# Normalisation prologue: six batches of x in flight, two of them staged in the adjacency buffer, with the engines' prologue order rearranged

A Trainium2 kernel in raw Bass, reviewed for correctness before it was run.

## The reference

~~~python
import numpy as np
import jax
import jax.numpy as jnp
def _softmax(x, axis=-1):
    return jax.nn.softmax(x, axis=axis)
def _gelu(x):
    return jax.nn.gelu(x, approximate=True)
def _silu(x):
    return jax.nn.silu(x)
def _sigmoid(x):
    return jax.nn.sigmoid(x)
def _layernorm(x, axis=-1, eps=1e-5):
    m = jnp.mean(x, axis=axis, keepdims=True)
    v = jnp.var(x, axis=axis, keepdims=True)
    return (x - m) / jnp.sqrt(v + eps)
def _scatter_add(tgt, idx, src, axis=0):
    return tgt.at[idx].add(src)
def _segment_sum(src, seg, n):
    return jax.ops.segment_sum(src, seg, n)
kernel_name = 'mk_adj_preln_d1_adj_256_0c8b20'
def setup_inputs(seed: int = 0):
    np.random.seed(seed)
    _w = jnp.asarray
    def _rec_inputs():
        import jax
        import jax.numpy as jnp
        _gk = jax.random.key(seed)
        x = -0.0002928 + 1 * jax.random.normal(jax.random.fold_in(_gk, 1), (8192, 256), jnp.float32)
        _a = jax.random.bernoulli(jax.random.fold_in(_gk, 2), 0.00195312, (8192, 8192))
        adj = _a.astype(jnp.int32)
        return x, adj
    x, adj = _rec_inputs()
    def _L0_gnn_setup():
        import jax, jax.numpy as jnp
        import numpy as np
        N = 16384
        F_IN = 256
        F_OUT = 256
        key = jax.random.key(seed)
        k1, k2, k3 = jax.random.split(key, 3)
        x = jax.random.normal(k1, (N, F_IN), dtype=jnp.float32)
        adj = jax.random.randint(k2, (N, N), 0, 2, dtype=jnp.int32)
        stdv = np.sqrt(6.0 / (2 * F_IN + F_OUT)).astype(np.float32)
        weight = jax.random.uniform(k3, (2 * F_IN, F_OUT), dtype=jnp.float32, minval=-stdv, maxval=stdv)
        bias = jnp.zeros((F_OUT,), dtype=jnp.float32)
        return {'x': x, 'adj': adj, 'weight': weight, 'bias': bias}
    _L0_gnn_all = _L0_gnn_setup()
    _L0_gnn_in = {k: v for k, v in _L0_gnn_all.items() if k in ('weight', 'bias', )}
    del _L0_gnn_all
    return {
        "x": x,
        "adj": adj,
        "L0_gnn_weight": _L0_gnn_in["weight"],
        "L0_gnn_bias": _L0_gnn_in["bias"],
    }
def reference(x, adj, L0_gnn_weight, L0_gnn_bias):
    import jax
    import jax.numpy as jnp
    def _L0_gnn_ref(x, adj, weight, bias):
        import jax, jax.numpy as jnp
        import numpy as np
        N = 16384
        F_IN = 256
        F_OUT = 256
        a = adj.astype(x.dtype)
        deg = jnp.sum(a, axis=1, keepdims=True)
        x1 = a @ x / deg
        n_x = jnp.concatenate([x1, x], axis=1)
        return n_x @ weight + bias
    h = jnp.maximum(_layernorm(x, axis=-1), 0.0)
    x = x + _L0_gnn_ref(h, adj, L0_gnn_weight, L0_gnn_bias)
    return x
_drawn_inputs = setup_inputs
def setup_inputs(seed=0):
    import zlib
    import numpy as np
    out = dict(_drawn_inputs(seed))
    spreads = {'L0_gnn_bias': (0.0, 0.1)}
    factors = {}
    for name, (base, spread) in spreads.items():
        noise = np.random.default_rng([zlib.crc32(name.encode()), seed]).standard_normal(out[name].shape)
        drawn = base * np.exp(spread * noise) if base else spread * noise
        out[name] = jnp.asarray(drawn.astype(out[name].dtype))
    for name, factor in factors.items():
        out[name] = (out[name] * factor).astype(out[name].dtype)
    return out
~~~

## The kernel before

This version passed the check below.

~~~python
import concourse.bass as bass
from concourse import mybir
from contextlib import ExitStack
def graph_layer_kernel(nc: bass.Bass, x: bass.AP, adj: bass.AP, weight: bass.AP, bias: bass.AP, out: bass.AP):
    fp32, fp16 = mybir.dt.float32, mybir.dt.float16
    i32, u32 = mybir.dt.int32, mybir.dt.uint32
    ALU = mybir.AluOpType
    ACT = mybir.ActivationFunctionType
    P = 128
    N, F = x.shape
    FO = weight.shape[1]
    Q = 4
    K = P // Q
    NT = N // P
    PAIRS = NT // 2
    C = N // Q
    FC = F // P
    SCALE = 2.0 ** 11
    EPS = 1e-5
    XB = 8
    NB = NT // XB
    NX = 4
    WITH = [[], [0, 1], [2], [3], [4, 5], [6], [7], []]
    assert Q == 4 and F == 256 and FO == 256 and F * SCALE ** 2 < 65504 ** 2 and len(WITH) == NB
    adj_v = adj.rearrange("(g t k e) (q c) -> t e q k g c", g=Q, k=K, e=2, q=Q)
    x_v = x.rearrange("(g t k e) f -> t e g k f", g=Q, k=K, e=2)
    out_v = out.rearrange("(g t k e) f -> t e g k f", g=Q, k=K, e=2)
    xb_v = x.rearrange("(g b t k e) f -> b g k t (e f)", g=Q, b=NB, k=K, e=2)
    ctx = ExitStack()
    with ctx:
        def sb(name, shape, dt):
            return ctx.enter_context(nc.sbuf_tensor(name, shape, dt))
        def ps(name, shape, dt):
            return ctx.enter_context(nc.psum_tensor(name, shape, dt))
        def sem(name):
            return ctx.enter_context(nc.semaphore(name))
        hparts = sb("hparts", [P, NT, 2 * F], fp16)
        stage = sb("stage", [P, 2, 2, 2, C], i32)
        cast = sb("cast", [P, 2, C], fp16)
        adjT = sb("adjT", [P, 2, PAIRS, Q, K], u32)
        work = sb("work", [P, NX * XB * F], fp32)
        xb = work[:, 0:NX * XB * F].rearrange("p (n t f) -> p n t f", n=NX, t=XB)
        o = 0
        xt = work[:, o:o + 2 * F].rearrange("p (n f) -> p n f", n=2)
        res = work[:, o + 2 * F:o + 4 * F].rearrange("p (n f) -> p n f", n=2)
        agg = work[:, o + 4 * F:o + 6 * F].rearrange("p (n f) -> p n f", n=2)
        tsb = work[:, o + 6 * F:o + 10 * F].rearrange("p (n c m) -> p n c m", n=2, c=2 * FC)
        low = work[:, o + 10 * F:o + 11 * F]
        wsb = sb("wsb", [P, 2 * FC, FO], fp32)
        biasb = sb("biasb", [P, FO], fp32)
        ident = sb("ident", [P, P], fp32)
        ident_s = sb("ident_s", [P, P], fp16)
        fold = sb("fold", [P, P], fp32)
        gmask = sb("gmask", [P, Q], fp32)
        rowsum = sb("rowsum", [P, 2, Q], fp32)
        degq = sb("degq", [P, Q], fp32)
        deg = sb("deg", [P, 1], fp32)
        rdeg = sb("rdeg", [P, 2], fp32)
        stats = sb("stats", [P, 2, XB, 6], fp32)
        mv = sb("mv", [P, 2, XB, 2], fp32)
        var = sb("var", [P, 2, XB], fp32)
        mneg = sb("mneg", [P, 2, XB], fp32)
        std = sb("std", [P, 2, XB], fp32)
        r0 = sb("r0", [P, 2, XB], fp32)
        r1 = sb("r1", [P, 2, XB], fp32)
        rs = sb("rs", [P, 2, XB], fp32)
        nb = sb("nb", [P, 2, XB], fp32)
        p_agg = [ps(f"p_agg{i}", [P, 2 * F], fp32) for i in range(2)]
        p_t = [ps(f"p_t{i}", [P, 2 * FC, P], fp32) for i in range(2)]
        p_out = [ps(f"p_out{i}", [P, 512], fp32) for i in range(2)]
        p_deg = ps("p_deg", [P, 512], fp32)
        adj16 = adjT[:, :, :, :, :].bitcast(fp16).rearrange("p s t g (k e) -> p s t (g k) e", e=2)
        cast32 = cast[:, :, :].bitcast(u32)
        x_in = [sem(f"x_in{i}") for i in range(NX)]
        w_in = sem("w_in")
        staged = [[sem(f"staged{e}{h}") for h in range(2)] for e in range(2)]
        consts = sem("consts")
        cstep = sem("cstep")
        stats_v = sem("stats_v")
        std_ready = sem("std_ready")
        recip_ready = sem("recip_ready")
        norm_ready = sem("norm_ready")
        relu_done = sem("relu_done")
        high_done = sem("high_done")
        h_ready = sem("h_ready")
        cast_done = sem("cast_done")
        group_done = sem("group_done")
        deg_done = sem("deg_done")
        deg_read = sem("deg_read")
        deg_sum = sem("deg_sum")
        rdeg_ready = sem("rdeg_ready")
        agg_done = sem("agg_done")
        low_ready = sem("low_ready")
        agg_ready = sem("agg_ready")
        t_done = sem("t_done")
        t_ready = sem("t_ready")
        out_done = sem("out_done")
        fin_done = sem("fin_done")
        xt_in = [sem(f"xt_in{e}") for e in range(2)]
        xt_ready = sem("xt_ready")
        sent = [sem(f"sent{e}") for e in range(2)]
        last_sent = sem("last_sent")
        vstep = sem("vstep")
        def after(eng, s, v):
            if not isinstance(v, int) or v > 0:
                eng.wait_ge(s, v)
        block = ctx.enter_context(nc.Block())
        @block.sync
        def _(sp):
            def load_x(b):
                if b >= NX:
                    sp.wait_ge(h_ready, b - NX + 1)
                for g in (0, 2, 1, 3):
                    sp.dma_start(xb[K * g:K * g + K, b % NX].rearrange("p (t e) f -> p t (e f)", e=2),
                                 xb_v[b, g]).then_inc(x_in[b % NX], 16)
            def load_adj(t, e, h):
                for q in (0, 2, 1, 3):
                    sp.dma_start(stage[K * q:K * q + K, e, h, :, :],
                                 adj_v[t, e, q, :, 2 * h:2 * h + 2, :]).then_inc(staged[e][h], 16)
            def load_adj_pair(t):
                for e in range(2):
                    for h in range(2):
                        after(sp, cast_done, t * 8 + (4 * e + 2 * h + 2 - 8))
                        load_adj(t, e, h)
            def load_xt_pair(t):
                for e in range(2):
                    after(sp, fin_done, t * 2 + (e - 1))
                    for g in range(Q):
                        sp.dma_start(xt[K * g:K * g + K, e, :], x_v[t, e, g]).then_inc(xt_in[e], 16)
            load_x(0)
            load_x(1)
            load_x(2)
            sp.dma_start(wsb[:, :, :], weight.rearrange("(c p) f -> p c f", p=P)).then_inc(w_in, 16)
            sp.dma_start(biasb[:, :], bias.rearrange("(a f) -> a f", a=1).broadcast_to([P, FO])).then_inc(w_in, 16)
            load_adj(0, 0, 0)
            load_x(3)
            load_adj(0, 0, 1)
            load_x(4)
            load_adj(0, 1, 0)
            load_x(5)
            load_adj(0, 1, 1)
            load_x(6)
            load_x(7)
            load_adj_pair(1)
            sp.wait_ge(h_ready, NB)
            load_xt_pair(0)
            with sp.Fori(2, PAIRS) as t:
                load_adj_pair(t)
                load_xt_pair(t - 1)
            load_xt_pair(PAIRS - 1)
            for e in range(2):
                sp.wait_ge(fin_done, NT - 1 + e)
                for g in range(Q):
                    sp.dma_start(out_v[PAIRS - 1, e, g], res[K * g:K * g + K, e, :]).then_inc(last_sent, 16)
            sp.wait_ge(last_sent, 2 * 16 * Q)
        @block.gpsimd
        def _(pool):
            made = [0]
            def step(ins):
                made[0] += 1
                ins.then_inc(cstep, 1)
                pool.wait_ge(cstep, made[0])
            step(pool.memset(ident[:, :], 0.0))
            step(pool.memset(ident_s[:, :], 0.0))
            step(pool.memset(fold[:, :], 0.0))
            step(pool.memset(gmask[:, :], 0.0))
            for m, fill, d in [(ident, 1.0, 0), (ident_s, 1.0 / SCALE, 0)] + \
                    [(fold, 1.0, d) for d in range(1 - Q, Q)]:
                step(pool.affine_select(out=m[:, :], in_=m[:, :], compare_op=ALU.not_equal, fill=fill,
                                        base=-K * d, pattern=[[-1, P]], channel_multiplier=1))
            for g in range(Q):
                last = pool.memset(gmask[K * g:K * g + K, g:g + 1], SCALE)
            last.then_inc(consts, 1)
            def norm_scale(b):
                s = b % 2
                pool.wait_ge(recip_ready, b + 1)
                if b >= 2:
                    pool.wait_ge(relu_done, b - 1)
                step(pool.tensor_tensor(r1[:, s], r0[:, s], r0[:, s], ALU.mult))
                step(pool.tensor_tensor(r1[:, s], r1[:, s], var[:, s], ALU.mult))
                step(pool.tensor_scalar(r1[:, s], r1[:, s], -0.5 * SCALE, 1.5 * SCALE, ALU.mult, ALU.add))
                step(pool.tensor_tensor(rs[:, s], r1[:, s], r0[:, s], ALU.mult))
                pool.tensor_tensor(nb[:, s], mneg[:, s], rs[:, s], ALU.mult).then_inc(norm_ready, 1)
            def low_part(b):
                pool.wait_ge(high_done, b + 1)
                hp = hparts[:, XB * b:XB * b + XB, :]
                pool.tensor_tensor(hp[:, :, F:2 * F], xb[:, b % NX], hp[:, :, 0:F],
                                   ALU.subtract).then_inc(h_ready, 1)
            norm_scale(0)
            for b in range(NB):
                if b + 1 < NB:
                    norm_scale(b + 1)
                low_part(b)
            pool.wait_ge(w_in, 32)
            def add_bias(t, e):
                pool.wait_ge(xt_in[e], t * (16 * Q) + 16 * Q)
                pool.tensor_tensor(xt[:, e, :], xt[:, e, :], biasb[:, :], ALU.add).then_inc(xt_ready, 1)
            def send(t, e):
                pool.wait_ge(fin_done, t * 2 + (e + 1))
                for g in range(Q):
                    pool.dma_start(out_v[t, e, g], res[K * g:K * g + K, e, :]).then_inc(sent[e], 16)
            add_bias(0, 0)
            add_bias(0, 1)
            with pool.Fori(1, PAIRS) as t:
                for e in range(2):
                    send(t - 1, e)
                    add_bias(t, e)
            for e in range(2):
                pool.wait_ge(sent[e], 16 * Q * (PAIRS - 1))
        @block.scalar
        def _(act):
            def sqrt_var(b):
                act.wait_ge(stats_v, b + 1)
                nc.scalar.activation(std[:, b % 2], var[:, b % 2], ACT.Sqrt).then_inc(std_ready, 1)
            def relu(b, part):
                act.wait_ge(norm_ready, b + 1)
                for i in part:
                    last = nc.scalar.activation(xb[:, b % NX, i], xb[:, b % NX, i], ACT.Relu,
                                                bias=nb[:, b % 2, i:i + 1], scale=rs[:, b % 2, i:i + 1])
                if part[-1] == XB - 1:
                    last.then_inc(relu_done, 1)
            def cast_group(t, e, g):
                if g % 2 == 0:
                    act.wait_ge(staged[e][g // 2], t * (16 * Q) + 16 * Q)
                after(act, group_done, t * 8 + (4 * e + g - 1))
                if g == 0:
                    after(act, deg_done, t * 2 + (e - 1))
                nc.scalar.activation(cast[:, g % 2], stage[:, e, g // 2, g % 2], ACT.Copy,
                                     accum_out=rowsum[:, e, g:g + 1]).then_inc(cast_done, 1)
            def scale_low(t, e):
                act.wait_ge(agg_done, t * 2 + (e + 1))
                act.wait_ge(rdeg_ready, t * 2 + (e + 1))
                after(act, agg_ready, t * 2 + e)
                nc.scalar.activation(low, p_agg[e][:, F:2 * F], ACT.Copy,
                                     scale=rdeg[:, e:e + 1]).then_inc(low_ready, 1)
            def copy_t(t, e):
                act.wait_ge(t_done, t * 2 + (e + 1))
                after(act, out_done, t * 2 + (e - 1))
                nc.scalar.activation(tsb[:, e], p_t[e][:, :, :], ACT.Copy).then_inc(t_ready, 1)
            def tile(t, e):
                cast_group(t, e, 0)
                cast_group(t, e, 1)
                scale_low(t - 1, e)
                cast_group(t, e, 2)
                cast_group(t, e, 3)
                copy_t(t - 1, e)
            sqrt_var(0)
            for b in range(NB):
                relu(b, range(XB // 2))
                if b + 1 < NB:
                    sqrt_var(b + 1)
                relu(b, range(XB // 2, XB))
                for i in WITH[b]:
                    cast_group(0, i // Q, i % Q)
            tile(1, 0)
            tile(1, 1)
            with act.Fori(2, PAIRS) as t:
                tile(t, 0)
                tile(t, 1)
            for e in range(2):
                scale_low(PAIRS - 1, e)
                copy_t(PAIRS - 1, e)
        @block.vector
        def _(dve):
            steps = [0]
            def step(ins):
                steps[0] += 1
                ins.then_inc(vstep, 1)
                dve.wait_ge(vstep, steps[0])
            def norm_stats(b):
                dve.wait_ge(x_in[b % NX], (b // NX + 1) * 16 * Q)
                s = b % 2
                for i in range(XB):
                    last = nc.vector.bn_stats(stats[:, s, i], xb[:, b % NX, i])
                step(last)
                for i in range(XB):
                    last = nc.vector.bn_aggr(mv[:, s, i], stats[:, s, i])
                step(last)
                nc.vector.tensor_scalar(var[:, s], mv[:, s, :, 1], EPS, None, ALU.add).then_inc(stats_v, 1)
                step(nc.vector.tensor_scalar(mneg[:, s], mv[:, s, :, 0], -1.0, None, ALU.mult))
            def recip_std(b):
                dve.wait_ge(std_ready, b + 1)
                nc.vector.reciprocal(r0[:, b % 2], std[:, b % 2]).then_inc(recip_ready, 1)
            def high_part(b):
                dve.wait_ge(relu_done, b + 1)
                nc.vector.tensor_copy(hparts[:, XB * b:XB * b + XB, 0:F], xb[:, b % NX]).then_inc(high_done, 1)
            def transpose_group(t, e, g):
                dve.wait_ge(cast_done, t * 8 + (4 * e + g + 1))
                if g == 0:
                    after(dve, agg_done, t * 2 + (e - 1))
                nc.vector.transpose(adjT[:, e, :, g, :], cast32[:, g % 2].rearrange("p (t k) -> p t k", k=K))\
                  .then_inc(group_done, 1)
            def degree(t, e):
                dve.wait_ge(deg_done, t * 2 + (e + 1))
                nc.vector.tensor_tensor(degq[:, :], p_deg[:, 0:Q], gmask[:, :], ALU.mult).then_inc(deg_read, 1)
                dve.wait_ge(deg_read, t * 2 + (e + 1))
                nc.vector.reduce_sum(deg[:, :], degq[:, :], axis=mybir.AxisListType.X).then_inc(deg_sum, 1)
                dve.wait_ge(deg_sum, t * 2 + (e + 1))
                nc.vector.reciprocal(rdeg[:, e:e + 1], deg[:, :]).then_inc(rdeg_ready, 1)
            def scale_high(t, e):
                dve.wait_ge(low_ready, t * 2 + (e + 1))
                after(dve, t_done, t * 2 + (e - 1))
                nc.vector.scalar_tensor_tensor(out=agg[:, e], in0=p_agg[e][:, 0:F], scalar=rdeg[:, e:e + 1],
                                               in1=low, op0=ALU.mult, op1=ALU.add).then_inc(agg_ready, 1)
            def finish(t, e):
                dve.wait_ge(out_done, t * 2 + (e + 1))
                dve.wait_ge(xt_ready, t * 2 + (e + 1))
                after(dve, sent[e], t * (16 * Q))
                nc.vector.tensor_tensor(res[:, e], p_out[e][:, 0:FO], xt[:, e], ALU.add).then_inc(fin_done, 1)
            def tile(t, e, finishing=True):
                transpose_group(t, e, 0)
                scale_high(t - 1, e)
                transpose_group(t, e, 1)
                degree(t - 1 + e, 1 - e)
                transpose_group(t, e, 2)
                transpose_group(t, e, 3)
                if finishing:
                    finish(t - 2 + e, 1 - e)
            dve.wait_ge(consts, 1)
            norm_stats(0)
            recip_std(0)
            norm_stats(1)
            for b in range(NB):
                if b + 1 < NB:
                    recip_std(b + 1)
                high_part(b)
                for i in WITH[b]:
                    transpose_group(0, i // Q, i % Q)
                if b + 2 < NB:
                    norm_stats(b + 2)
            degree(0, 0)
            tile(1, 0, finishing=False)
            tile(1, 1)
            tile(2, 0)
            tile(2, 1)
            with dve.Fori(3, PAIRS) as t:
                tile(t, 0)
                tile(t, 1)
            T = PAIRS
            scale_high(T - 1, 0)
            degree(T - 1, 1)
            finish(T - 2, 1)
            scale_high(T - 1, 1)
            finish(T - 1, 0)
            finish(T - 1, 1)
        @block.tensor
        def _(pe):
            def products(e, tiles):
                for j in tiles:
                    last = nc.tensor.matmul(p_agg[e][:, :], adj16[:, e, j // 2, :, j % 2], hparts[:, j, :],
                                            start=(j == 0), stop=(j == NT - 1))
                if tiles[-1] == NT - 1:
                    last.then_inc(agg_done, 1)
            def degree(t, e):
                pe.wait_ge(cast_done, t * 8 + (4 * e + 4))
                after(pe, deg_read, t * 2 + e)
                nc.tensor.matmul(p_deg[:, 0:Q], fold[:, :], rowsum[:, e, :], start=True, stop=True)\
                  .then_inc(deg_done, 1)
            def transpose_h(t, e):
                after(pe, t_ready, t * 2 + (e - 1))
                for c in range(FC):
                    for part in range(2):
                        nc.tensor.matmul(p_t[e][:, FC + c, :],
                                         hparts[:, t * 2 + e, part * F + c * P:part * F + (c + 1) * P],
                                         ident_s[:, :], start=(part == 0), stop=(part == 1))
            def transpose_agg(t, e):
                pe.wait_ge(agg_ready, t * 2 + (e + 1))
                for c in range(FC):
                    last = nc.tensor.transpose(p_t[e][:, c, :], agg[:, e, c * P:(c + 1) * P], ident[:, :])
                last.then_inc(t_done, 1)
            def weigh(t, e):
                pe.wait_ge(t_ready, t * 2 + (e + 1))
                after(pe, fin_done, t * 2 + (e - 1))
                for c in range(2 * FC):
                    last = nc.tensor.matmul(p_out[e][:, 0:FO], tsb[:, e, c, :], wsb[:, c, :],
                                            start=(c == 0), stop=(c == 2 * FC - 1))
                last.then_inc(out_done, 1)
            def tile(t, e, work):
                pe.wait_ge(group_done, t * 8 + (4 * e + 4))
                degree(t, e)
                at = 0
                for j, job in work:
                    products(e, range(at, j))
                    job()
                    at = j
                products(e, range(at, NT))
            def steady(t, e):
                tile(t, e, [(20, lambda: transpose_agg(t - 1 + e, 1 - e)),
                            (44, lambda: weigh(t - 1 + e, 1 - e)),
                            (50, lambda: transpose_h(t, e))])
            pe.wait_ge(consts, 1)
            pe.wait_ge(w_in, 32)
            pe.wait_ge(group_done, Q)
            degree(0, 0)
            for b in range(NB - 2):
                pe.wait_ge(h_ready, b + 1)
                products(0, range(XB * b, XB * b + XB))
            pe.wait_ge(group_done, 2 * Q)
            degree(0, 1)
            products(1, range(XB))
            for b in (NB - 2, NB - 1):
                pe.wait_ge(h_ready, b + 1)
                products(0, range(XB * b, XB * b + XB))
                if b == NB - 2:
                    products(1, range(XB, 3 * XB))
            products(1, range(3 * XB, NT))
            transpose_h(0, 0)
            transpose_h(0, 1)
            tile(1, 0, [(16, lambda: transpose_agg(0, 0)), (40, lambda: weigh(0, 0)),
                        (44, lambda: transpose_agg(0, 1)), (60, lambda: transpose_h(1, 0))])
            tile(1, 1, [(4, lambda: weigh(0, 1)), (20, lambda: transpose_agg(1, 0)),
                        (44, lambda: weigh(1, 0)), (50, lambda: transpose_h(1, 1))])
            with pe.Fori(2, PAIRS) as t:
                steady(t, 0)
                steady(t, 1)
            transpose_agg(PAIRS - 1, 1)
            weigh(PAIRS - 1, 1)
_INS = ['x', 'adj', 'L0_gnn_weight', 'L0_gnn_bias']
_OUTS = [((8192, 256), 'float32')]
def kernel(**inputs):
    import numpy as _np
    import concourse.bacc as _bacc
    from concourse import mybir as _mybir
    from concourse.bass_utils import run_bass_kernel_spmd as _run
    nc = _bacc.Bacc("TRN2", target_bir_lowering=False, num_devices=1)
    arrays, args = {}, []
    for name in _INS:
        a = _np.ascontiguousarray(inputs[name])
        arrays[f"in_{name}_dram"] = a
        args.append(nc.dram_tensor(f"in_{name}_dram", a.shape, _mybir.dt.from_np(a.dtype), kind="ExternalInput").ap())
    for i, (shape, dtype) in enumerate(_OUTS):
        dt = _mybir.dt.from_np(_np.dtype(dtype))
        args.append(nc.dram_tensor(f"out_{i}_dram", shape, dt, kind="ExternalOutput").ap())
    graph_layer_kernel(nc, *args)
    r = _run(nc, [arrays], core_ids=[0])
    return r.results[0]["out_0_dram"]
~~~

## The change

The change lets the prologue fetch six batches of `x` before any buffer must be freed. Batches 4 and 5 go into the still unused `stage[:, 1, 1]`, and batches 6 and 7 reuse the first two slots of `work`. Each batch gets its own arrival semaphore, and the last adjacency load of tile pair 0 is held back until the borrowed part of `stage` is free. ScalarE takes the square root of the next batch before the ReLU of the current one, and VectorE computes statistics two batches ahead before it makes the fp16 high parts, so the normalisation chain waits less.

~~~diff
--- before.py
+++ after.py
@@ -19,9 +19,9 @@
     EPS = 1e-5
     XB = 8
     NB = NT // XB
     NX = 4
-    WITH = [[], [0, 1], [2], [3], [4, 5], [6], [7], []]
+    WITH = [[], [0, 1], [2], [3], [], [4], [5], [6, 7]]
     assert Q == 4 and F == 256 and FO == 256 and F * SCALE ** 2 < 65504 ** 2 and len(WITH) == NB
     adj_v = adj.rearrange("(g t k e) (q c) -> t e q k g c", g=Q, k=K, e=2, q=Q)
     x_v = x.rearrange("(g t k e) f -> t e g k f", g=Q, k=K, e=2)
     out_v = out.rearrange("(g t k e) f -> t e g k f", g=Q, k=K, e=2)
@@ -38,9 +38,11 @@
         stage = sb("stage", [P, 2, 2, 2, C], i32)
         cast = sb("cast", [P, 2, C], fp16)
         adjT = sb("adjT", [P, 2, PAIRS, Q, K], u32)
         work = sb("work", [P, NX * XB * F], fp32)
-        xb = work[:, 0:NX * XB * F].rearrange("p (n t f) -> p n t f", n=NX, t=XB)
+        xwork = work[:, :].rearrange("p (n t f) -> p n t f", n=NX, t=XB)
+        xstage = stage[:, 1, 1].bitcast(fp32).rearrange("p n (t f) -> p n t f", t=XB)
+        xb = [xwork[:, b] for b in range(NX)] + [xstage[:, 0], xstage[:, 1], xwork[:, 0], xwork[:, 1]]
         o = 0
         xt = work[:, o:o + 2 * F].rearrange("p (n f) -> p n f", n=2)
         res = work[:, o + 2 * F:o + 4 * F].rearrange("p (n f) -> p n f", n=2)
         agg = work[:, o + 4 * F:o + 6 * F].rearrange("p (n f) -> p n f", n=2)
@@ -70,9 +72,9 @@
         p_out = [ps(f"p_out{i}", [P, 512], fp32) for i in range(2)]
         p_deg = ps("p_deg", [P, 512], fp32)
         adj16 = adjT[:, :, :, :, :].bitcast(fp16).rearrange("p s t g (k e) -> p s t (g k) e", e=2)
         cast32 = cast[:, :, :].bitcast(u32)
-        x_in = [sem(f"x_in{i}") for i in range(NX)]
+        x_in = [sem(f"x_in{b}") for b in range(NB)]
         w_in = sem("w_in")
         staged = [[sem(f"staged{e}{h}") for h in range(2)] for e in range(2)]
         consts = sem("consts")
         cstep = sem("cstep")
@@ -107,13 +109,13 @@
         block = ctx.enter_context(nc.Block())
         @block.sync
         def _(sp):
             def load_x(b):
-                if b >= NX:
-                    sp.wait_ge(h_ready, b - NX + 1)
+                if b >= NX + 2:
+                    sp.wait_ge(h_ready, b - NX - 1)
                 for g in (0, 2, 1, 3):
-                    sp.dma_start(xb[K * g:K * g + K, b % NX].rearrange("p (t e) f -> p t (e f)", e=2),
-                                 xb_v[b, g]).then_inc(x_in[b % NX], 16)
+                    sp.dma_start(xb[b][K * g:K * g + K].rearrange("p (t e) f -> p t (e f)", e=2),
+                                 xb_v[b, g]).then_inc(x_in[b], 16)
             def load_adj(t, e, h):
                 for q in (0, 2, 1, 3):
                     sp.dma_start(stage[K * q:K * q + K, e, h, :, :],
                                  adj_v[t, e, q, :, 2 * h:2 * h + 2, :]).then_inc(staged[e][h], 16)
@@ -135,13 +137,14 @@
             load_adj(0, 0, 0)
             load_x(3)
             load_adj(0, 0, 1)
             load_x(4)
+            load_x(5)
             load_adj(0, 1, 0)
-            load_x(5)
-            load_adj(0, 1, 1)
             load_x(6)
             load_x(7)
+            sp.wait_ge(h_ready, 6)
+            load_adj(0, 1, 1)
             load_adj_pair(1)
             sp.wait_ge(h_ready, NB)
             load_xt_pair(0)
             with sp.Fori(2, PAIRS) as t:
@@ -183,9 +186,9 @@
                 pool.tensor_tensor(nb[:, s], mneg[:, s], rs[:, s], ALU.mult).then_inc(norm_ready, 1)
             def low_part(b):
                 pool.wait_ge(high_done, b + 1)
                 hp = hparts[:, XB * b:XB * b + XB, :]
-                pool.tensor_tensor(hp[:, :, F:2 * F], xb[:, b % NX], hp[:, :, 0:F],
+                pool.tensor_tensor(hp[:, :, F:2 * F], xb[b], hp[:, :, 0:F],
                                    ALU.subtract).then_inc(h_ready, 1)
             norm_scale(0)
             for b in range(NB):
                 if b + 1 < NB:
@@ -211,15 +214,14 @@
         def _(act):
             def sqrt_var(b):
                 act.wait_ge(stats_v, b + 1)
                 nc.scalar.activation(std[:, b % 2], var[:, b % 2], ACT.Sqrt).then_inc(std_ready, 1)
-            def relu(b, part):
+            def relu(b):
                 act.wait_ge(norm_ready, b + 1)
-                for i in part:
-                    last = nc.scalar.activation(xb[:, b % NX, i], xb[:, b % NX, i], ACT.Relu,
+                for i in range(XB):
+                    last = nc.scalar.activation(xb[b][:, i], xb[b][:, i], ACT.Relu,
                                                 bias=nb[:, b % 2, i:i + 1], scale=rs[:, b % 2, i:i + 1])
-                if part[-1] == XB - 1:
-                    last.then_inc(relu_done, 1)
+                last.then_inc(relu_done, 1)
             def cast_group(t, e, g):
                 if g % 2 == 0:
                     act.wait_ge(staged[e][g // 2], t * (16 * Q) + 16 * Q)
                 after(act, group_done, t * 8 + (4 * e + g - 1))
@@ -245,12 +247,11 @@
                 cast_group(t, e, 3)
                 copy_t(t - 1, e)
             sqrt_var(0)
             for b in range(NB):
-                relu(b, range(XB // 2))
                 if b + 1 < NB:
                     sqrt_var(b + 1)
-                relu(b, range(XB // 2, XB))
+                relu(b)
                 for i in WITH[b]:
                     cast_group(0, i // Q, i % Q)
             tile(1, 0)
             tile(1, 1)
@@ -267,12 +268,12 @@
                 steps[0] += 1
                 ins.then_inc(vstep, 1)
                 dve.wait_ge(vstep, steps[0])
             def norm_stats(b):
-                dve.wait_ge(x_in[b % NX], (b // NX + 1) * 16 * Q)
+                dve.wait_ge(x_in[b], 16 * Q)
                 s = b % 2
                 for i in range(XB):
-                    last = nc.vector.bn_stats(stats[:, s, i], xb[:, b % NX, i])
+                    last = nc.vector.bn_stats(stats[:, s, i], xb[b][:, i])
                 step(last)
                 for i in range(XB):
                     last = nc.vector.bn_aggr(mv[:, s, i], stats[:, s, i])
                 step(last)
@@ -282,9 +283,9 @@
                 dve.wait_ge(std_ready, b + 1)
                 nc.vector.reciprocal(r0[:, b % 2], std[:, b % 2]).then_inc(recip_ready, 1)
             def high_part(b):
                 dve.wait_ge(relu_done, b + 1)
-                nc.vector.tensor_copy(hparts[:, XB * b:XB * b + XB, 0:F], xb[:, b % NX]).then_inc(high_done, 1)
+                nc.vector.tensor_copy(hparts[:, XB * b:XB * b + XB, 0:F], xb[b]).then_inc(high_done, 1)
             def transpose_group(t, e, g):
                 dve.wait_ge(cast_done, t * 8 + (4 * e + g + 1))
                 if g == 0:
                     after(dve, agg_done, t * 2 + (e - 1))
@@ -322,13 +323,13 @@
             norm_stats(1)
             for b in range(NB):
                 if b + 1 < NB:
                     recip_std(b + 1)
+                if b + 2 < NB:
+                    norm_stats(b + 2)
                 high_part(b)
                 for i in WITH[b]:
                     transpose_group(0, i // Q, i % Q)
-                if b + 2 < NB:
-                    norm_stats(b + 2)
             degree(0, 0)
             tile(1, 0, finishing=False)
             tile(1, 1)
             tile(2, 0)
~~~

## The check

The check is the build for the chip, then a run in the instruction-level simulator with its race detector on. The run must end, and the outputs must be finite and agree with the reference within bounds. The ways it can end:

A. it passes
B. a data race: two accesses to the same memory (SBUF, PSUM or DRAM) that nothing orders, a PSUM bank conflict among them
C. a semaphore race: a wait that different increments can meet, or an increment or clear that is not ordered with a wait and can change what the wait sees
D. deadlock or hang: instructions wait on each other for ever, whether the build finds the cycle, the simulator stops, or the run times out
E. NaN or inf turns up in an output or on the way
F. wrong values: finite, but they differ from the reference by more than the check allows
G. a read of memory that was never written or still holds another tile's data, or an access out of bounds
H. the build refuses the kernel: no space, an operand or instruction that the hardware rules do not allow, or a check of the builder such as low-precision accumulation
I. the chip stops the program with an error

## The review, before the run

**Batch buffers.** `xb[4]` and `xb[5]` alias `stage[:, 1, 1]`: 2 x 2048 int32 words, viewed as 2 x 8 x 256 fp32, so the sizes match. The overwriting load sits behind `sp.wait_ge(h_ready, 6)`, and `low_part(5)` is the last reader. `xb[6]` and `xb[7]` reuse the slots of batches 0 and 1. They wait for `h_ready` of `b - NX - 1`, which is 1 and 2, so `low_part(0)` and `low_part(1)` are finished. `xt`, `res`, `agg`, `tsb` and `low` overlap those slots, but `xt` loads wait for `h_ready` 8, and the rest follow a complete aggregation. Safe.

**Arrival counts.** Each `x_in[b]` gets four DMAs of 16, and `dve.wait_ge(x_in[b], 16 * Q)` waits for 64. Safe.

**Progress.** Casts 6 and 7 now run after `relu(7)`. Their load needs `h_ready` 6, which needs `high_part(5)`, `recip_std(6)`, `sqrt_var(6)` and `norm_stats(6)`; none of these depends on casts 6 or 7. Cast 7 waits for `group_done` 6, given by group 5 at `b = 6`. PE's wait for `group_done` 8 and then `deg_read` 1 is met once VectorE leaves its prologue loop. No cycle found.

**Two-slot statistics buffers.** These deserve the least trust, because two orders changed at once. `norm_stats(b + 2)` writes `var[:, s]` and `mneg[:, s]` with the same `s` as batch `b`. Their readers for batch `b` are `sqrt_var(b)` on ScalarE and `norm_scale(b)` on GpSimd, through `r1[:, s], var[:, s]` and `nb[:, s], mneg[:, s], rs[:, s]`.

In the old order `high_part(b)` came first on VectorE. Its `relu_done >= b + 1` implied `norm_ready >= b + 1`, so GpSimd had finished reading. In the new order `norm_stats(b + 2)` comes before `high_part(b)`. Its incoming edges are these:
- `recip_std(b + 1)` waits for `std_ready >= b + 2`. ScalarE now runs `sqrt_var(b + 1)` before `relu(b)`, so this reaches only `relu(b - 1)` and `norm_ready >= b`. The old split ReLU would have carried `norm_ready >= b + 1` here.
- The preceding `high_part(b - 1)` gives `relu_done >= b`, which covers only `norm_scale(b - 1)`.
- `x_in[b + 2]` carries no wait below batch 6. For batches 6 and 7 it carries `h_ready` 1 and 2, far short of `norm_scale(4)` and `norm_scale(5)`.
- The cast waits of `WITH[b - 1]` follow `relu(b - 1)` and add nothing.

Take `b = 0`. VectorE passes `recip_std(1)` once `sqrt_var(0)` and `sqrt_var(1)` are done. It then runs `norm_stats(2)` and writes `var[:, 0]` and `mneg[:, 0]`. GpSimd's `norm_scale(0)` waits only for `recip_ready >= 1`, and nothing VectorE has waited for shows that it finished. The read and the later write are unordered, and this repeats through `b = 5`. The GpSimd operations are short and eight `bn_stats` precede the write, so values would probably come out right. A detector that follows semaphore edges still has an unordered pair.

**Other slots.** `r0[:, s]` is safe: `recip_std(b + 2)` follows `high_part(b)`. `std[:, s]` is safe: `sqrt_var(b + 2)` waits for `stats_v >= b + 3`, after `recip_std(b)` on VectorE. `rs` and `nb` are guarded by `pool.wait_ge(relu_done, b - 1)`. `stats` and `mv` stay on VectorE, with `step` between.

**Build and numerics.** The bitcast keeps a 4-byte element, capacity is unchanged and the arithmetic is the same. PSUM use and the steady loops are untouched.

Chances: A 8%, B 86%, C 1%, D 1%, E 0.5%, F 2%, G 0.5%, H 1%, I 0%.

Forecast: B.

## The result

The version failed with a data race.

~~~text
RaceCondition: Single-core race (core 0)
WRITE(var) without proper synchronization with prior op READ(var) which is Pool instruction #24, but this WRITE is only synchronized with Pool instructions through #22.
Prior Instruction I-355 :  PL TensorTensor wait:S[cstep]>=14 out=[dt.float32@r1_set:[[16, 128], [1, 8]]] in=[dt.float32@r1_set:[[16, 128], [1, 8]], dt.float32@var_set:[[16, 128], [1, 8]]] op=AluOpType.mult  update:S[cstep]++1
Current Instruction I-828 : DVE TensorScalarPtr wait:S[vstep]>=8 out=[dt.float32@var_set:[[16, 128], [1, 8]]] in=[dt.float32@mv_set+1:[[32, 128], [2, 8]], 0.00001] op0=AluOpType.add reverse0=False op1=AluOpType.bypass reverse1=False apply_transpose=False is_tensor_scalar_addr=False is_scalar_tensor_tensor=False is_tensor_tensor_scan=False negate_second_output=False  update:S[stats_v]++1
~~~

## The repair

A later version passed the same check. Against the failing version:

~~~diff
--- before.py
+++ after.py
@@ -19,7 +19,7 @@
     EPS = 1e-5
     XB = 8
     NB = NT // XB
-    NX = 4
+    NX = 3
     WITH = [[], [0, 1], [2], [3], [], [4], [5], [6, 7]]
     assert Q == 4 and F == 256 and FO == 256 and F * SCALE ** 2 < 65504 ** 2 and len(WITH) == NB
     adj_v = adj.rearrange("(g t k e) (q c) -> t e q k g c", g=Q, k=K, e=2, q=Q)
@@ -41,7 +41,7 @@
         work = sb("work", [P, NX * XB * F], fp32)
         xwork = work[:, :].rearrange("p (n t f) -> p n t f", n=NX, t=XB)
         xstage = stage[:, 1, 1].bitcast(fp32).rearrange("p n (t f) -> p n t f", t=XB)
-        xb = [xwork[:, b] for b in range(NX)] + [xstage[:, 0], xstage[:, 1], xwork[:, 0], xwork[:, 1]]
+        xb = [xwork[:, b] for b in range(NX)] + [xstage[:, 0], xstage[:, 1]] + [xwork[:, b] for b in range(NX)]
         o = 0
         xt = work[:, o:o + 2 * F].rearrange("p (n f) -> p n f", n=2)
         res = work[:, o + 2 * F:o + 4 * F].rearrange("p (n f) -> p n f", n=2)
@@ -59,14 +59,14 @@
         deg = sb("deg", [P, 1], fp32)
         rdeg = sb("rdeg", [P, 2], fp32)
         stats = sb("stats", [P, 2, XB, 6], fp32)
-        mv = sb("mv", [P, 2, XB, 2], fp32)
-        var = sb("var", [P, 2, XB], fp32)
-        mneg = sb("mneg", [P, 2, XB], fp32)
-        std = sb("std", [P, 2, XB], fp32)
-        r0 = sb("r0", [P, 2, XB], fp32)
-        r1 = sb("r1", [P, 2, XB], fp32)
-        rs = sb("rs", [P, 2, XB], fp32)
-        nb = sb("nb", [P, 2, XB], fp32)
+        mv = sb("mv", [P, NB, XB, 2], fp32)
+        var = sb("var", [P, NB, XB], fp32)
+        mneg = sb("mneg", [P, NB, XB], fp32)
+        std = sb("std", [P, NB, XB], fp32)
+        r0 = sb("r0", [P, NB, XB], fp32)
+        r1 = sb("r1", [P, NB, XB], fp32)
+        rs = sb("rs", [P, NB, XB], fp32)
+        nb = sb("nb", [P, NB, XB], fp32)
         p_agg = [ps(f"p_agg{i}", [P, 2 * F], fp32) for i in range(2)]
         p_t = [ps(f"p_t{i}", [P, 2 * FC, P], fp32) for i in range(2)]
         p_out = [ps(f"p_out{i}", [P, 512], fp32) for i in range(2)]
@@ -142,7 +142,7 @@
             load_adj(0, 1, 0)
             load_x(6)
             load_x(7)
-            sp.wait_ge(h_ready, 6)
+            sp.wait_ge(h_ready, 5)
             load_adj(0, 1, 1)
             load_adj_pair(1)
             sp.wait_ge(h_ready, NB)
@@ -175,15 +175,12 @@
                 last = pool.memset(gmask[K * g:K * g + K, g:g + 1], SCALE)
             last.then_inc(consts, 1)
             def norm_scale(b):
-                s = b % 2
                 pool.wait_ge(recip_ready, b + 1)
-                if b >= 2:
-                    pool.wait_ge(relu_done, b - 1)
-                step(pool.tensor_tensor(r1[:, s], r0[:, s], r0[:, s], ALU.mult))
-                step(pool.tensor_tensor(r1[:, s], r1[:, s], var[:, s], ALU.mult))
-                step(pool.tensor_scalar(r1[:, s], r1[:, s], -0.5 * SCALE, 1.5 * SCALE, ALU.mult, ALU.add))
-                step(pool.tensor_tensor(rs[:, s], r1[:, s], r0[:, s], ALU.mult))
-                pool.tensor_tensor(nb[:, s], mneg[:, s], rs[:, s], ALU.mult).then_inc(norm_ready, 1)
+                step(pool.tensor_tensor(r1[:, b], r0[:, b], r0[:, b], ALU.mult))
+                step(pool.tensor_tensor(r1[:, b], r1[:, b], var[:, b], ALU.mult))
+                step(pool.tensor_scalar(r1[:, b], r1[:, b], -0.5 * SCALE, 1.5 * SCALE, ALU.mult, ALU.add))
+                step(pool.tensor_tensor(rs[:, b], r1[:, b], r0[:, b], ALU.mult))
+                pool.tensor_tensor(nb[:, b], mneg[:, b], rs[:, b], ALU.mult).then_inc(norm_ready, 1)
             def low_part(b):
                 pool.wait_ge(high_done, b + 1)
                 hp = hparts[:, XB * b:XB * b + XB, :]
@@ -214,12 +211,12 @@
         def _(act):
             def sqrt_var(b):
                 act.wait_ge(stats_v, b + 1)
-                nc.scalar.activation(std[:, b % 2], var[:, b % 2], ACT.Sqrt).then_inc(std_ready, 1)
+                nc.scalar.activation(std[:, b], var[:, b], ACT.Sqrt).then_inc(std_ready, 1)
             def relu(b):
                 act.wait_ge(norm_ready, b + 1)
                 for i in range(XB):
                     last = nc.scalar.activation(xb[b][:, i], xb[b][:, i], ACT.Relu,
-                                                bias=nb[:, b % 2, i:i + 1], scale=rs[:, b % 2, i:i + 1])
+                                                bias=nb[:, b, i:i + 1], scale=rs[:, b, i:i + 1])
                 last.then_inc(relu_done, 1)
             def cast_group(t, e, g):
                 if g % 2 == 0:
@@ -270,18 +267,17 @@
                 dve.wait_ge(vstep, steps[0])
             def norm_stats(b):
                 dve.wait_ge(x_in[b], 16 * Q)
-                s = b % 2
                 for i in range(XB):
-                    last = nc.vector.bn_stats(stats[:, s, i], xb[b][:, i])
+                    last = nc.vector.bn_stats(stats[:, b % 2, i], xb[b][:, i])
                 step(last)
                 for i in range(XB):
-                    last = nc.vector.bn_aggr(mv[:, s, i], stats[:, s, i])
+                    last = nc.vector.bn_aggr(mv[:, b, i], stats[:, b % 2, i])
                 step(last)
-                nc.vector.tensor_scalar(var[:, s], mv[:, s, :, 1], EPS, None, ALU.add).then_inc(stats_v, 1)
-                step(nc.vector.tensor_scalar(mneg[:, s], mv[:, s, :, 0], -1.0, None, ALU.mult))
+                nc.vector.tensor_scalar(var[:, b], mv[:, b, :, 1], EPS, None, ALU.add).then_inc(stats_v, 1)
+                step(nc.vector.tensor_scalar(mneg[:, b], mv[:, b, :, 0], -1.0, None, ALU.mult))
             def recip_std(b):
                 dve.wait_ge(std_ready, b + 1)
-                nc.vector.reciprocal(r0[:, b % 2], std[:, b % 2]).then_inc(recip_ready, 1)
+                nc.vector.reciprocal(r0[:, b], std[:, b]).then_inc(recip_ready, 1)
             def high_part(b):
                 dve.wait_ge(relu_done, b + 1)
                 nc.vector.tensor_copy(hparts[:, XB * b:XB * b + XB, 0:F], xb[b]).then_inc(high_done, 1)
~~~

## Which parts matter

Each of these was run through the same check:

- only the part of the repair at lines 22 to 22 (from `NX = 4`) of the failing version: was refused by the build ("IndexError: list index out of range /   line 435, in kernel: graph_layer_kernel(nc, *args) /   line 110, in graph_layer_kernel: @block.sync")
- only the part of the repair at lines 62 to 145 (from `mv = sb("mv", [P, 2, XB, 2], fp32)`) of the failing version: was refused by the build ("AssertionError: ran out of SBUF while allocating tensor std (dt.float32[128, 8, 8]); need 256B, have 64B (base=229280, top=229344) /   line 435, in kernel: graph_layer_kernel(nc, *args) /   line 65, in graph_layer_kernel: std = sb("std", [P, NB, XB], fp32)")
- only the part of the repair at lines 178 to 186 (from `s = b % 2`) of the failing version: was refused by the build ("IndexError: index 2 for dimension 1 is out of range [0, 2) for [128, 2, 8]. Note bass does not support negative indexing. /   line 432, in kernel: graph_layer_kernel(nc, *args) /   line 159, in graph_layer_kernel: @block.gpsimd")
- only the part of the repair at lines 217 to 217 (from `nc.scalar.activation(std[:, b % 2], var[:, b % 2], ACT.Sqrt).then_inc(`) of the failing version: was refused by the build ("IndexError: index 2 for dimension 1 is out of range [0, 2) for [128, 2, 8]. Note bass does not support negative indexing. /   line 435, in kernel: graph_layer_kernel(nc, *args) /   line 213, in graph_layer_kernel: @block.scalar")
- only the part of the repair at lines 222 to 284 (from `bias=nb[:, b % 2, i:i + 1], scale=rs[:, b % 2, i:i + 1])`) of the failing version: was refused by the build ("IndexError: index 2 for dimension 1 is out of range [0, 2) for [128, 2, 8]. Note bass does not support negative indexing. /   line 434, in kernel: graph_layer_kernel(nc, *args) /   line 213, in graph_layer_kernel: @block.scalar")
- the repair without its part at lines 22 to 22 (from `NX = 4`) of the failing version: was refused by the build ("AssertionError: ran out of SBUF while allocating tensor std (dt.float32[128, 8, 8]); need 256B, have 64B (base=229280, top=229344) /   line 431, in kernel: graph_layer_kernel(nc, *args) /   line 65, in graph_layer_kernel: std = sb("std", [P, NB, XB], fp32)")

## Why

**The pair in the message.** Both instructions can be counted out.

- On GpSimd, `step` runs for four memsets and nine `affine_select`s (`ident`, `ident_s`, seven for `fold`), which makes 13. The first operation of `norm_scale(0)` makes `cstep` 14. The instruction waiting for `cstep` 14 is therefore its second operation, `step(pool.tensor_tensor(r1[:, s], r1[:, s], var[:, s], ALU.mult))`, reading slot 0.
- On VectorE, each `norm_stats` takes three `vstep`s. Batches 0 and 1 use 1 to 6. The write waiting for `vstep` 8 follows the second step of `norm_stats(2)`. It is `nc.vector.tensor_scalar(var[:, s], mv[:, s, :, 1], EPS, None, ALU.add)`, again slot 0.

So batch 2's variance overwrites batch 0's, and nothing shows that GpSimd has finished reading it.

**Why no edge exists.** Before `norm_stats(2)`, VectorE has waited for `consts`, arrivals of x, its own `vstep`, and `std_ready` up to 2. `consts` covers only GpSimd's setup. ScalarE raises `std_ready` to 2 in `sqrt_var(1)`, which now precedes `relu(0)`. ScalarE has therefore not yet waited for `norm_ready`. The tool's "only synchronized with Pool instructions through #22" agrees with this, though how it numbers instructions is not shown.

**Two moves together.** In the old VectorE order, `high_part(b)` preceded `norm_stats(b + 2)`, and its `relu_done` implied `norm_ready`. In the old ScalarE order, half of `relu(b)` preceded `sqrt_var(b + 1)`, so `std_ready` implied it as well. Either path alone would have ordered the pair. The change removed both. That reading comes from the code; neither half was run alone.

By the same trace `mneg[:, s]` is exposed, through the last operation of `norm_scale`. The message shown names only `var`.

**What the repair does.** It gives `var` and `mneg` a slot per batch: `[P, NB, XB]`, indexed by `b`. No slot is written a second time, so the conflict is gone. This is a cure, not a silencing of the detector.

The other lines serve it or accompany it:

- `NX = 3` makes room. Without it the build stops at `std` with "need 256B, have 64B". The smaller `work` frees 8 KiB per partition.
- The longer `xb` list follows from `NX = 3`: the old list would hold seven entries, which fits the "list index out of range" of the run with that part alone.
- `sp.wait_ge(h_ready, 5)` follows too, because batches 3 and 4 now borrow `stage`. Waiting for 6 would be stricter, not unsafe.
- Widening `rs` and `nb` permits dropping `pool.wait_ge(relu_done, b - 1)`. Widening `mv`, `std`, `r0` and `r1` is not needed for this race: their reuse was already ordered.

**What the runs settle.** Every partial version shown was refused by the build. They show that widening all eight arrays needs the space and that the new indexing needs the wider shapes. They do not isolate `var` and `mneg`.

**Smaller repairs, not run.** One is a `dve.wait_ge(norm_ready, b + 1)` before `norm_stats(b + 2)`. It closes no cycle, since `norm_scale(b)` needs only `recip_std(b)` and work before it, but it gives up some of the overlap. Another is to widen only `var` and `mneg`. The failed allocation implies about 512 bytes spare with the old shapes, and this needs 384, if allocations are not padded.

## On a chip

It could do harm: the architecture page of the Trainium skill says engines run in parallel with only semaphores between them and calls unsynchronised access to the same memory a real hazard. If GpSimd ran late, it would refine a batch's reciprocal deviation with a later batch's variance, or shift the batch by a later batch's mean, giving finite wrong values. The code puts a good deal of VectorE work before the overwrite, so a slip may be rare, and no chip run is shown.

## The review in hindsight

The forecast was right, down to the batch: it named `norm_scale(0)` on GpSimd against `norm_stats(2)` on VectorE, slot 0, and the tool reported that pair. The deciding step was to list every edge into `norm_stats(b + 2)` under the new order and ask which batch of `norm_ready` each one carries. It found that `std_ready` now reaches only `relu(b - 1)`, because ScalarE had been reordered too.

One gap is small. The review named `sqrt_var(b)` as a reader of `var` but never closed it explicitly. `std_ready >= b + 2` does close it.

## What to carry to other kernels

When work on a double-buffered slot is moved earlier, list every reader of the slot on other engines and find, for each, the semaphore that orders the new write after it. An order may rest on a chain through a third engine, so check all reordered engines together: here either old order would have carried the edge, by the code, and the change removed both. Before giving each trip its own slot, count the SBUF bytes; here doing so for all eight arrays needed another buffer to shrink.
